# A change to a kernel

A Trainium2 kernel in raw Bass. Each change is traced through the code before it is run; then its result is given, and at the end why.

## The kernel

This version passes the check below. Parts that the changes do not touch are left out, as marked.

~~~python
from contextlib import ExitStack
import concourse.bass as bass
from concourse import mybir
P = 128
WIN = 64
TILES = 4
GE = P * TILES
HEADS, HD = 8, 16
RAD, SPH, HID = 64, 32, 256
EPS = 1e-5
AVG_NEIGHBORS = 16.0
UNROLL = 4
FIRST, LAST = 3, 2
DEG_UNROLL = 2
CHUNK = 4
# ... lines 16 to 22 left out
class Step:
# ... lines 24 to 35 left out
    def slot(self, k):
        return self.c % k
    def round(self, k):
        per_pass = (self.total - self.slot(k) + k - 1) // k
        return self.p * per_pass + self.i * (self.unroll // k) + self.c // k
# ... lines 41 to 44 left out
class MlpSemaphores:
    def __init__(self, sem, sems, w):
        self.s_x = sems(f"s_x_{w}_", 2)
        self.s_hi = sem(f"s_hi_{w}")
        self.s_lo = sem(f"s_lo_{w}")
# ... lines 50 to 62 left out
def at(eng, value):
    return value if isinstance(value, int) else eng.snap(value)
def ds(start, size):
    return bass.DynSlice(start, size)
def build(nc, x, x_pad, src_idx, src_e, dst_e, dst_row, dst_first, cut_e, rad_t, sph_t, w_l0, b_l0, rad_w0, rad_b0,
          rad_w1, rad_b1, sph_w0, sph_b0, sph_w1, sph_b1, wq, wk, wv, out):
    N, D = x.shape
    NB = x_pad.shape[1]
    NP = NB * P
    G = dst_row.shape[0]
    COLS = G * TILES
    WINDOWS = NP // WIN
# ... lines 75 to 78 left out
    CHUNKS = -(-NB // CHUNK)
    XS_DVE = 0, NB * 3 // 10, NB * 6 // 10
    XS_ACT = NB * 6 // 10, NB * 8 // 10, NB
    HI = NP // WIN
    with ExitStack() as ctx:
        def sb(name, shape, dt=F32):
            return ctx.enter_context(nc.sbuf_tensor(name, shape, dt))
        def sem(name):
            return ctx.enter_context(nc.semaphore(name))
        def sems(name, k):
            return [sem(f"{name}{i}") for i in range(k)]
        first_d = nc.dram_tensor("first_d", (1, PAIRS), F32).ap()
        relrow_d = nc.dram_tensor("relrow_d", (G, GE), BF16).ap()
# ... lines 92 to 106 stand in the diff
        prod = sb("prod", [P, 2, TILES * D])
        w_sb = sb("w_sb", [P, 2, TILES * D])
        msg = sb("msg", [P, 2, TILES, D])
        red = sb("red", [P, 2, TILES, HEADS])
        alpha = sb("alpha", [P, 2, TILES, HEADS])
        rel0 = sb("rel0", [P, COLS])
        rel = sb("rel", [P, COLS])
        cut = sb("cut", [P, COLS])
        relrow0 = sb("relrow0", [PAIRS, 2, GE])
        relrow = sb("relrow", [PAIRS, 2, GE], BF16)
# ... lines 117 to 120 left out
        iota_win = sb("iota_win", [P, WIN])
        iota_part = sb("iota_part", [P, 1])
# ... lines 123 to 126 left out
        dinv = sb("dinv", [P, NB])
        deg = sb("deg", [P, NB])
        w_l0_sb = sb("w_l0_sb", [P, D])
        b_l0_sb = sb("b_l0_sb", [P, D])
        wqkv = sb("wqkv", [P, 3 * D])
        w0_raw = sb("w0_raw", [P, 2, HID])
        w0_hi = sb("w0_hi", [P, 2, HID], F32R)
        w0_lo = sb("w0_lo", [P, 2, HID], F32R)
        b0 = sb("b0", [P, 4])
        w1 = sb("w1", [P, 4, D])
        b1_row = sb("b1_row", [1, 3, D])
        b1_parts = sb("b1_parts", [1, 3, TILES * D], BF16)
        b1_bf = sb("b1_bf", [3, TILES * D], BF16)
# ... lines 140 to 145 stand in the diff
        dig_i = sb("dig_i", [P, 2, COLS], I32)
        dig = sb("dig", [P, 2, DEG_STEPS * DEG_COLS], BF16)
        iota_dig = sb("iota_dig", [P, WIN, DEG_COLS], BF16)
        iota_tmp = sb("iota_tmp", [P, WIN, DEG_COLS])
        lo_hot = sb("lo_hot", [P, 2, WIN, DEG_COLS], BF16)
        hi_hot = sb("hi_hot", [P, 2, HI, DEG_COLS], BF16)
        dst_ei = sb("dst_ei", [P, COLS], I32)
        dst_rowi = sb("dst_rowi", [PAIRS, 2, GE], I32)
# ... lines 154 to 161 stand in the diff
        hid_ps = bank[0:4]
        w_ps = bank[4]
        q_ps = bank[5:7]
        sum_ps = bank[7]
        sum1_ps = bank[5:7]
        s_dst = sem("s_dst")
        s_src = sem("s_src")
        s_wts = sem("s_wts")
        s_const = sem("s_const")
        s_first = sem("s_first")
# ... lines 172 to 181 left out
        s_pass1 = sem("s_pass1")
        s_idx1 = sems("s_idx1_", 4)
        s_gath1 = sems("s_gath1_", 4)
        s_hot1 = sem("s_hot1")
        s_sum1 = sem("s_sum1")
        s_acc1 = sem("s_acc1")
        s_conv = sem("s_conv")
        s_row = sem("s_row")
        s_bn = sem("s_bn")
        s_mv = sem("s_mv")
# ... lines 192 to 204 stand in the diff
        s_relrow = sem("s_relrow")
        s_idx2 = sems("s_idx2_", 4)
        s_gath2 = sems("s_gath2_", 4)
        s_rr = sems("s_rr", 2)
        s_qw = sems("s_qw", 2)
        mlp1, mlp2 = MlpSemaphores(sem, sems, 1), MlpSemaphores(sem, sems, 2)
        s_wcopy = sem("s_wcopy")
        s_wstore = sems("s_wstore", 2)
        s_wload = sems("s_wload", 2)
        s_hott = sem("s_hott")
# ... lines 215 to 221 left out
        s_acc2 = sem("s_acc2")
        s_ftr = sem("s_ftr")
        s_frow = sem("s_frow")
        s_fbn = sem("s_fbn")
        s_fmv = sem("s_fmv")
        s_fvar = sem("s_fvar")
        s_fstd = sem("s_fstd")
        s_finv = sem("s_finv")
        s_fshift = sem("s_fshift")
# ... lines 231 to 237 stand in the diff
        @block.sync
        def _(sp):
            sp.dma_start(src_i[:, :], src_e).then_inc(s_src, 16)
            sp.dma_start(base_i[:, :], dst_first).then_inc(s_dst, 16)
            sp.dma_start(dst_ei[:, :], dst_e).then_inc(s_dst, 16)
            sp.dma_start(dst_rowi[:, :, :], dst_row.rearrange("(p j) e -> p j e", j=2)).then_inc(s_dst, 16)
            sp.dma_start(x_raw, x_pad).then_inc(s_wts, 16)
            sp.dma_start(cut[:, :], cut_e).then_inc(s_wts, 16)
            sp.dma_start(w_l0_sb[:, :], w_l0).then_inc(s_wts, 16)
            sp.dma_start(b_l0_sb[:, :], b_l0.partition_broadcast(P)).then_inc(s_wts, 16)
            for j, w in enumerate((wq, wk, wv)):
                sp.dma_start(wqkv[:, j * D:(j + 1) * D], w).then_inc(s_wts, 16)
# ... lines 250 to 253 left out
            for j, b in enumerate((rad_b0, sph_b0)):
                sp.dma_start(b0[:, 2 * j:2 * j + 2], b.rearrange("(c p) -> p c", p=P),
                             allow_slow_non_contiguous=True).then_inc(s_wts, 16)
            for j, w in enumerate((rad_w1, sph_w1)):
                sp.dma_start(w1[:, 2 * j:2 * j + 2, :], w.rearrange("(c p) f -> p c f", p=P)).then_inc(s_wts, 16)
            for j, b in enumerate((rad_b1, sph_b1)):
                sp.dma_start(b1_row[0:1, j, :], b.rearrange("(o f) -> o f", o=1)).then_inc(s_wts, 16)
            sp.wait_ge(s_set, SET.first)
            sp.dma_start(first_d, base_f[0:1, :]).then_inc(s_first, 16)
            sp.wait_ge(s_first, 16)
            sp.dma_start(base_f[:, :], first_d[0, :].partition_broadcast(P)).then_inc(s_firstb, 16)
# ... lines 265 to 276 left out
            def load_features(s, mlp, odd):
                edge = at(sp, (s.n * 2 + odd) * GE)
                if not s.before(2):
                    sp.wait_ge(mlp.s_lo, (s - 2).tick + 1)
                sp.dma_start(xraw[:, s.slot(2), 0, :], rad_t[:, ds(edge, GE)]).then_inc(mlp.s_x[s.slot(2)], 16)
                for j in range(2):
                    sp.dma_start(xraw[j * SPH:(j + 1) * SPH, s.slot(2), 1, :],
                                 sph_t[:, ds(edge, GE)]).then_inc(mlp.s_x[s.slot(2)], 16)
            def load_idx(s, s_idx, s_gath):
                first = at(sp, s.n * 2)
                if not s.before(4):
                    for j in range(2):
                        sp.wait_ge(s_gath[2 * s.slot(2) + j], ((s - 4).round(2) + 1) * 16 * TILES)
                sp.dma_start(idx[:, s.slot(4), :].rearrange("p (j t) -> p j t", j=2),
                             src_idx[:, ds(first, 2), :]).then_inc(s_idx[s.slot(4)], 16)
            def store_weights(s):
                row = at(sp, s.n * P)
                sp.wait_ge(s_wcopy, s.tick + 1)
                sp.dma_start(w_d[ds(row, P), :],
                             w_sb[:, s.slot(2), :]).then_inc(s_wstore[s.slot(2)], 16)
# ... lines 297 to 302 left out
                    store_weights(s - 2)
                    store_weights(s - 1)
                    store_weights(s)
            with sp.Fori(0, n_pass) as p:
                run_steps(sp, PAIRS, sweep1, p)
                sp.wait_ge(s_acc1, p * PAIRS + PAIRS)
                sp.sem_inc(s_sp_pass, 1)
                for j in range(2):
                    sp.wait_ge(s_wstore[j], (p + 1) * 16 * ((PAIRS + 1 - j) // 2))
                    sp.sem_inc(s_sp_pass, 1)
            for c in range(CHUNKS):
# ... lines 314 to 323 stand in the diff
                load_features(s, mlp2, 1)
                row, first = at(sp, s.n * P), at(sp, s.n * 2)
# ... lines 326 to 339 stand in the diff
                             w_d[ds(row, P), :]).then_inc(s_wload[a], 16)
            with sp.Fori(0, n_pass) as p:
                sp.wait_ge(s_pass2, p * 4 + 3)
                sp.dma_start(relrow_d.rearrange("(p j) e -> p j e", j=2), relrow[:, :, :]).then_inc(s_relrow, 16)
                sp.wait_ge(s_relrow, p * 16 + 16)
                run_steps(sp, PAIRS, sweep2, p)
                sp.wait_ge(s_acc2, p * PAIRS + PAIRS)
                sp.sem_inc(s_sp_pass, 1)
            for c in range(CHUNKS):
                sp.wait_ge(s_fnorm, blocks(c)[-1] + 1)
                full = [b for b in blocks(c) if (b + 1) * P <= N]
                if full:
                    sp.dma_start(out[full[0] * P:(full[-1] + 1) * P, :].rearrange("(b p) f -> p b f", p=P),
                                 nodes[:, full[0]:full[-1] + 1, :]).then_inc(s_out, 16)
            if N % P:
                sp.dma_start(out[N // P * P:N, :], nodes[0:N % P, N // P, :]).then_inc(s_out, 16)
            sp.wait_ge(s_out, 16 * (-(-(N // P) // CHUNK) + (1 if N % P else 0)))
        @block.gpsimd
        def _(pool):
            pool.iota(iota_tmp[:, :, :], [[1, WIN], [0, DEG_COLS]], base=0, channel_multiplier=0,
                      allow_small_or_imprecise_dtypes=True).then_inc(s_const, 1)
# ... lines 361 to 372 stand in the diff
            done = [0]
            def step(ins):
                done[0] += 1
                ins.then_inc(s_set, 1)
                return done[0]
            def step_wait(v):
                pool.wait_ge(s_set, v)
            pool.wait_ge(s_dst, 48)
            v = step(pool.tensor_copy(base_f[0:1, :], base_i[:, :]))
            assert v == SET.first, v
# ... lines 383 to 388 left out
            v = step(pool.tensor_tensor(rel[:, :].rearrange("p (g t) -> p g t", t=2 * TILES),
                                        dst_f[:, :].rearrange("p (g t) -> p g t", t=2 * TILES),
                                        base_f[:, :].unsqueeze(2).to_broadcast([P, PAIRS, 2 * TILES]), ALU.subtract))
# ... lines 392 to 395 left out
            for part in range(3):
                step_wait(v)
                v = step(pool.tensor_copy(b1_parts[:, part, :].rearrange("p (t f) -> p t f", t=TILES),
                                          b1_row[:, 2:3, :].to_broadcast([1, TILES, D])))
                if part < 2:
                    step_wait(v)
                    v = step(pool.tensor_tensor(b1_row[:, 2, :], b1_row[:, 2, :], b1_parts[:, part, 0:D], ALU.subtract))
# ... lines 403 to 406 left out
            v = step(pool.tensor_tensor(w0_lo[:, :, :], w0_raw[:, :, :], w0_hi[:, :, :].bitcast(F32), ALU.subtract))
            step_wait(v)
            for j in (1, 3):
                v = step(pool.tensor_tensor(w0_hi[j * SPH:(j + 1) * SPH, 1, :], w0_raw[j * SPH:(j + 1) * SPH, 1, :],
                                            w0_hi[j * SPH:(j + 1) * SPH, 1, :].bitcast(F32), ALU.subtract))
                step_wait(v)
            step(pool.tensor_scalar(wqkv[:, 0:D], wqkv[:, 0:D], 1.0 / (HD ** 0.5 * AVG_NEIGHBORS), None, ALU.mult))
            v = step(pool.tensor_tensor(nodes[:, :, :], x_raw, b_l0_sb[:, :].unsqueeze(1).to_broadcast([P, NB, D]),
# ... lines 415 to 419 left out
            def gather(s, s_idx, s_gath, used, table, width):
                pool.wait_ge(s_idx[s.slot(4)], s.round(4) * 16 + 16)
                for j in range(2):
                    k = 2 * s.slot(2) + j
# ... lines 424 to 426 left out
                    for t in range(TILES):
                        pool.indirect_dma_start(gath[:, k, t * width:(t + 1) * width], None, table,
                                                bass.IndirectOffsetOnAxis(ap=idx[:, s.slot(4), j * TILES + t:j * TILES + t + 1], axis=0)
                                                ).then_inc(s_gath[k], 16)
            def used1(s, j):
                return s_sum1, s.tick + 1
            def used2(s, j):
                return s_msg, s.tick * 2 + j + 1
            with pool.Fori(0, n_pass) as p:
                run_steps(pool, PAIRS, lambda s: gather(s, s_idx1, s_gath1, used1, xs_d, D), p)
# ... lines 437 to 444 stand in the diff
        @block.scalar
        def _(act):
            act.wait_ge(s_pre, PRE.deg)
            act.activation(dinv[:, :], dinv[:, :], ACT.Sqrt).then_inc(s_degp, 1)
            act.wait_ge(s_wts, WEIGHTS)
            act.wait_ge(s_pre, PRE.dinv)
            for b in range(XS_ACT[0], NB):
                act.activation(xs_sb[:, b, :], x_raw[:, b, :], ACT.Copy, scale=dinv[:, b:b + 1]).then_inc(s_xsa, 1)
            act.wait_ge(s_set, SET.all)
            act.wait_ge(s_xsa, NB - XS_ACT[0])
            act.wait_ge(s_pre, PRE.passes)
            n_pass = passes(act)
            def split_hi(s, mlp):
                act.wait_ge(mlp.s_x[s.slot(2)], (s.round(2) + 1) * 48)
                if not s.before(2):
                    act.wait_ge(mlp.s_l1, ((s - 2).tick + 1) * 4)
                act.activation(xsplit[0:RAD, s.slot(2), :, :], xraw[:, s.slot(2), :, :], ACT.Copy).then_inc(mlp.s_hi, 1)
            def silu(s, mlp):
                for c in range(4):
# ... lines 464 to 466 left out
                    act.activation(hid[:, s.slot(2), c, :], hid_ps[c][:, :], ACT.Silu,
                                   bias=b0[:, c:c + 1]).then_inc(mlp.s_silu, 1)
# ... lines 469 to 477 left out
            def sweep1(s):
                activate(s, mlp1)
                act.wait_ge(mlp1.s_w, s.tick + 1)
                if not s.before(2):
                    act.wait_ge(s_wstore[s.slot(2)], ((s - 2).round(2) + 1) * 16)
                act.activation(w_sb[:, s.slot(2), :], w_ps[:, :], ACT.Copy).then_inc(s_wcopy, 1)
            with act.Fori(0, n_pass) as p:
                run_steps(act, PAIRS, sweep1, p)
                for j in range(2):
                    act.wait_ge(s_wstore[j], (p + 1) * 16 * ((PAIRS + 1 - j) // 2))
                act.wait_ge(s_acc1, p * PAIRS + PAIRS)
            def root(c, s_var, s_std):
# ... lines 490 to 525 stand in the diff
        def _(pe):
            def count(s):
                b = s.slot(2)
                pe.wait_ge(s_hot, s.n + 1)
                for t in range(DEG_COLS):
                    one = isinstance(s.n, int)
                    mm = pe.matmul(bank[1][0:WIN, 0:HI], lo_hot[:, b, :, t], hi_hot[:, b, :, t],
                                   start=(one and s.n == 0 and t == 0),
                                   stop=(one and s.n == DEG_STEPS - 1 and t == DEG_COLS - 1),
# ... lines 535 to 541 stand in the diff
            n_pass = passes(pe)
            pe.wait_ge(s_wts, WEIGHTS)
            pe.wait_ge(s_set, SET.all)
            pe.wait_ge(s_b1, 16)
            def layer1(s, mlp):
                b = s.slot(2)
                pe.wait_ge(mlp.s_lo, s.tick + 1)
                for c in range(4):
                    if not s.before(1):
                        pe.wait_ge(mlp.s_silu, (s - 1).tick * 4 + c + 1)
                    m, cols = c // 2, slice((c % 2) * P, (c % 2) * P + P)
                    mm = pe.matmul(hid_ps[c][:, :], w0_hi[:, m, cols], xsplit[:, b, m, :], start=True, stop=(m == 1))
                    if m == 0:
                        mm = pe.matmul(hid_ps[c][:, :], w0_lo[:, m, cols], xsplit[:, b, m, :], start=False, stop=True)
                    mm.then_inc(mlp.s_l1, 1)
            def layer2(s, mlp, s_read, per_step):
                b = s.slot(2)
                if not s.before(1):
                    pe.wait_ge(s_read, s.tick * per_step)
                pe.matmul(w_ps[:, :], ones_bf[:, :], b1_bf[:, :], start=True, stop=False, skip_group_check=True)
                for c in range(4):
                    pe.wait_ge(mlp.s_silu, s.tick * 4 + c + 1)
                    for t in range(TILES):
                        mm = pe.matmul(w_ps[:, t * D:(t + 1) * D], hid[:, b, c, t * P:(t + 1) * P], w1[:, c, :],
                                       start=False, stop=(c == 3), skip_group_check=True)
                mm.then_inc(mlp.s_w, 1)
            def sum1(s):
                b = s.slot(2)
# ... lines 570 to 572 left out
                for j in range(2):
                    k = 2 * b + j
                    pe.wait_ge(s_gath1[k], (s.round(2) + 1) * 16 * TILES)
                    for t in range(TILES):
                        mm = pe.matmul(sum1_ps[b][:, 0:WIN], gath[:, k, t * D:(t + 1) * D],
                                       onehot[:, b, j * TILES + t, :], start=(j == 0 and t == 0),
                                       stop=(j == 1 and t == TILES - 1))
                mm.then_inc(s_sum1, 1)
# ... lines 581 to 591 left out
            def convolve(c):
                if c >= 2:
                    pe.wait_ge(s_row, blocks(c - 2)[-1] + 1)
                for b in blocks(c):
                    at = b % CHUNK * D
                    mm = pe.matmul(bank[c % 2][:, at:at + D], acc[:, b * P:(b + 1) * P], w_l0_sb[:, :],
                                   start=True, stop=True, skip_group_check=True)
                mm.then_inc(s_conv, 1)
            def transpose(c):
                if c >= 2:
                    pe.wait_ge(s_trc, c - 1)
                for b in blocks(c):
                    pe.wait_ge(s_norm, b + 1)
                    at = b % CHUNK * P
                    mm = pe.transpose(bank[2 + c % 2][:, at:at + P], nodes[:, b, :], ident[:, :])
# ... lines 607 to 618 stand in the diff
                if c + 2 < CHUNKS:
                    convolve(c + 2)
                transpose(c)
                if c >= 1:
                    project(c - 1)
            project(CHUNKS - 1)
            pe.wait_ge(s_projc, NB)
# ... lines 626 to 637 stand in the diff
                if j == 0 and not s.before(1):
                    pe.wait_ge(s_acc2, s.tick)
                for t in range(TILES):
                    mm = pe.matmul(sum_ps[:, 0:WIN], msg[:, j, t, :], onehot[:, s.slot(2), j * TILES + t, :],
                                   start=(j == 0 and t == 0), stop=(j == 1 and t == TILES - 1),
                                   skip_group_check=True)
                mm.then_inc(s_sum2, 1)
            def sweep2(s):
                if s.before(1):
                    layer1(s, mlp2)
# ... lines 648 to 664 left out
            for c in range(CHUNKS):
                if c >= 2:
                    pe.wait_ge(s_frow, c - 1)
                for b in blocks(c):
                    at = b % CHUNK * P
                    mm = pe.transpose(bank[c % 2][:, at:at + P], acc[:, b * P:(b + 1) * P], ident[:, :])
                mm.then_inc(s_ftr, 1)
        @block.vector
        def _(dve):
# ... lines 674 to 684 left out
            dve.wait_ge(s_const, 2)
            pre(dve.tensor_copy(iota_dig[:, :, :], iota_tmp[:, :, :]))
            dve.wait_ge(s_src, 16)
            pre(dve.tensor_scalar(dig_i[:, 0, :], src_i[:, :], WIN - 1, None, ALU.bitwise_and))
            v = pre(dve.tensor_scalar(dig_i[:, 1, :], src_i[:, :], WIN.bit_length() - 1, None, ALU.logical_shift_right))
# ... lines 690 to 692 left out
            def hots(s):
                b = s.slot(2)
                if not s.before(2):
                    dve.wait_ge(s_degmm, (s - 2).n + 1)
                for j, (hot, w) in enumerate(((lo_hot, WIN), (hi_hot, HI))):
                    digits = dig[:, j, ds(s.n * DEG_COLS, DEG_COLS)].unsqueeze(1).to_broadcast([P, w, DEG_COLS])
# ... lines 699 to 702 left out
            by_half = bank[1][0:WIN, 0:HI].rearrange("p (b h) -> p h b", h=2)
            pre(dve.tensor_copy(deg[0:WIN, :], by_half[:, 0, :]))
            v = pre(dve.tensor_copy(deg[WIN:P, :], by_half[:, 1, :]))
# ... lines 706 to 714 left out
            v = pre(dve.scalar_tensor_tensor(out=dinv[:, :], in0=deg[:, :], scalar=0.5, in1=dinv[:, :],
                                             op0=ALU.is_gt, op1=ALU.mult))
# ... lines 717 to 719 left out
            for j in range(2):
                own = slice(XS_DVE[j], XS_DVE[j + 1])
                v = pre(dve.tensor_tensor(xs_sb[:, own, :], x_raw[:, own, :],
                                          dinv[:, own].unsqueeze(2).to_broadcast([P, own.stop - own.start, D]),
                                          ALU.mult))
                assert v == PRE.xs + j, v
            v = pre(dve.tensor_scalar(small[:, 0:1], small[:, 0:1], WIN - 0.5, None, ALU.is_gt))
# ... lines 727 to 729 left out
            assert v == PRE.viol, v
            dve.wait_ge(s_viol, 1)
            v = pre(dve.tensor_scalar(small[:, 3:4], bank[0][:, 0:1], 0.5, None, ALU.is_lt))
            pre_wait(v)
            v = pre(dve.tensor_scalar(passes_i[:, :], small[0:1, 3:4], float(1 - WINDOWS), float(WINDOWS),
                                      ALU.mult, ALU.add))
            assert v == PRE.passes, v
            v = pre(dve.tensor_scalar(base_f[:, :], base_f[:, :], small[:, 3:4], None, ALU.mult))
            v_rb = pre(dve.tensor_scalar(small[0:PAIRS, 4:5], relrow0[:, 0, 0:1], small[0:PAIRS, 3:4], None, ALU.mult))
            pre_wait(v)
# ... lines 740 to 746 stand in the diff
            n_pass = passes(dve)
            def start_pass(p, s_pass, rows):
                dve.tensor_scalar(rel[:, :], rel0[:, :], off[:, 0:1], None, ALU.subtract).then_inc(s_pass, 1)
                if rows:
                    dve.tensor_scalar(relrow[:, :, :], relrow0[:, :, :], off[0:PAIRS, 0:1], None,
                                      ALU.subtract).then_inc(s_pass, 1)
                else:
                    dve.tensor_copy(small[:, 6:7], off[:, 0:1]).then_inc(s_pass, 1)
                dve.tensor_scalar(base_i[:, :], base_f[0:1, :], off[0:1, 0:1], None, ALU.add).then_inc(s_pass, 1)
                dve.wait_ge(s_pass, p * 4 + 3)
                dve.tensor_scalar(off[:, :], off[:, :], float(WIN), None, ALU.add).then_inc(s_pass, 1)
                dve.wait_ge(s_pass, p * 4 + 4)
            def one_hot(s):
                at = rel[:, ds(s.n * 2 * TILES, 2 * TILES)].unsqueeze(2).to_broadcast([P, 2 * TILES, WIN])
                nodes_in = iota_win[:, :].unsqueeze(1).to_broadcast([P, 2 * TILES, WIN])
                return dve.tensor_tensor(onehot[:, s.slot(2), :, :], at, nodes_in, ALU.is_equal)
            def split_lo(s, mlp):
                dve.wait_ge(mlp.s_hi, s.tick + 1)
                dve.tensor_tensor(xsplit[RAD:P, s.slot(2), :, :], xraw[:, s.slot(2), :, :],
                                  xsplit[0:RAD, s.slot(2), :, :].bitcast(F32), ALU.subtract).then_inc(mlp.s_lo, 1)
            bases = [None] * UNROLL
            def load_base(s):
                if isinstance(s.n, int):
                    bases[0] = dve.value_load(base_i[0:1, s.n - 1:s.n], min_val=0, max_val=NP - 1)
                elif s.c == FIRST:
                    _, bases[:] = nc.values_load_multi_w_load_instructions(
                        base_i[0:1, ds(s.n - 1, UNROLL)], engines=[mybir.EngineType.DVE], min_val=0, max_val=NP - 1,
# ... lines 774 to 776 left out
            def add_window(s, ps, value, s_sum, s_acc):
# ... lines 778 to 780 left out
                here = acc[:, ds(bases[0], WIN)]
                dve.tensor_tensor(here, here, ps[:, 0:WIN], ALU.add).then_inc(s_acc, 1)
            def sweep1(s):
# ... lines 784 to 793 left out
                if not s.before(1):
                    add_window(s - 1, sum1_ps[(s - 1).slot(2)], s.tick, s_sum1, s_acc1)
                if not s.is_last(2):
                    split_lo(s + 2, mlp1)
                if s.is_last():
                    load_base(s + 1)
                    add_window(s, sum1_ps[s.slot(2)], s.tick + 1, s_sum1, s_acc1)
# ... lines 801 to 804 left out
            def statistics(c, row, s_row, rows_done, s_bn, s_mv):
                own = blocks(c)
                for b in range(own[0], own[-1] + 3):
                    if b in own:
                        row(b)
                    if b - 1 in own:
                        dve.wait_ge(s_row, rows_done(b - 1))
                        dve.bn_stats(stats[:, b - 1, :], nodes[:, b - 1, :]).then_inc(s_bn, 1)
                    if b - 2 in own:
                        dve.wait_ge(s_bn, b - 1)
                        dve.bn_aggr(meanvar[:, b - 2, :], stats[:, b - 2, :]).then_inc(s_mv, 1)
            def variance(c, s_mv, s_var):
                own = slice(blocks(c)[0], blocks(c)[-1] + 1)
                dve.wait_ge(s_mv, own.stop)
                dve.tensor_scalar(rstd[:, own], meanvar[:, own, 1], EPS, None, ALU.add).then_inc(s_var, 1)
            def inverse(c, s_std, s_inv):
                own = slice(blocks(c)[0], blocks(c)[-1] + 1)
                dve.wait_ge(s_std, c + 1)
                dve.reciprocal(rstd[:, own], rstd[:, own]).then_inc(s_inv, 1)
            def layer0_row(b):
                if b % CHUNK == 0:
                    dve.wait_ge(s_conv, b // CHUNK + 1)
                at = b % CHUNK * D
# ... lines 828 to 851 stand in the diff
                def times_k(j):
                    dve.wait_ge(s_gath2[2 * s.slot(2) + j], (s.round(2) + 1) * 16 * TILES)
                    dve.wait_ge(s_q, s.tick * 2 + j + 1)
                    dve.tensor_tensor(prod[:, j, :].rearrange("p (t f) -> p t f", t=TILES), kv[j][:, :, 0, :],
                                      q_ps[j][:, :].rearrange("p (t f) -> p t f", t=TILES), ALU.mult).then_inc(s_qk, 1)
                def times_w(j):
                    dve.wait_ge(s_qk, s.tick * 2 + j + 1)
                    if j == 0:
                        dve.wait_ge(s_wload[s.slot(2)], (s.round(2) + 1) * 16)
                        w = w_sb[:, s.slot(2), :]
# ... lines 862 to 864 left out
                    dve.tensor_tensor(prod[:, j, :], prod[:, j, :], w, ALU.mult).then_inc(s_qkw, 1)
# ... lines 866 to 869 left out
                def times_cutoff(j):
                    weight = cut[:, ds(s.n * 2 * TILES + j * TILES, TILES)].unsqueeze(2).to_broadcast([P, TILES, HEADS])
                    dve.wait_ge(s_red, s.tick * 2 + j + 1)
                    dve.tensor_tensor(alpha[:, j, :, :], red[:, j, :, :], weight, ALU.mult).then_inc(s_al, 1)
                def message(j):
                    a = alpha[:, j, :, :].unsqueeze(3).to_broadcast([P, TILES, HEADS, HD])
                    dve.wait_ge(s_al, s.tick * 2 + j + 1)
                    dve.tensor_tensor(msg[:, j, :, :].rearrange("p t (h d) -> p t h d", d=HD),
                                      kv[j][:, :, 1, :].rearrange("p t (h d) -> p t h d", d=HD), a,
                                      ALU.mult).then_inc(s_msg, 1)
# ... lines 880 to 910 left out
            pre_wait(v_off)
            dve.wait_ge(s_clear, 1)
            with dve.Fori(0, n_pass) as p:
                start_pass(p, s_pass2, True)
                run_steps(dve, PAIRS, sweep2, p)
                dve.wait_ge(s_acc2, p * PAIRS + PAIRS)
            def layer1_row(b):
                if b % CHUNK == 0:
                    c = b // CHUNK
# ... lines 920 to 937 stand in the diff
    xs = 12
    viol = 15
    passes = 17
class SET:
    first = 1
    rel = 4
    b1 = 10
    all = 16
def _pad(a, n, fill):
# ... lines 947 to 950 left out
def kernel(**inputs):
# ... lines 952 to 956 left out
    groups = -(-e // GE)
    groups += groups % 2
    ep, nb = groups * GE, -(-n // P)
# ... lines 960 to 963 left out
    arrays = {
# ... lines 965 to 969 left out
        "dst_row": dst.reshape(groups, GE),
        "dst_first": np.ascontiguousarray(dst.reshape(-1, 2 * GE)[:, 0]).reshape(1, -1),
# ... lines 972 to 981 left out
    args = {k: nc.dram_tensor(f"in_{k}", v.shape, mybir.dt.from_np(v.dtype), kind="ExternalInput").ap()
            for k, v in arrays.items()}
    args["out"] = nc.dram_tensor("out_0", a["x"].shape, F32, kind="ExternalOutput").ap()
# ... lines 985 to 987 left out
~~~

## The check

Each version is built for the chip and then run in the instruction-level simulator with its race detector on. The run must end, and the outputs must be finite and agree with the reference within bounds. A version can fail by a data race, a semaphore race, a deadlock, NaN or inf, wrong values, a read of memory that it has not written, or a refusal by the build. The simulator fills memory that was never written with NaN and refuses most reads of bytes that still belong to an earlier tile.

## Change 1, to the kernel above

~~~diff
--- before.py
+++ after.py
@@ -92,15 +92,15 @@
         xs_d = nc.dram_tensor("xs_d", (NP, D), F32).ap()
         kv_d = nc.dram_tensor("kv_d", (NP, 2 * D), F32).ap()
         w_d = nc.dram_tensor("w_d", (PAIRS * P, TILES * D), F32).ap()
-        q_d = nc.dram_tensor("q_d", (NP + WIN, D), F32).ap()
+        q_d = nc.dram_tensor("q_d", (3, NP + WIN, D), BF16).ap()
         acc = sb("acc", [P, NP + WIN])
         nodes = sb("nodes", [P, NB, D])
         gath = sb("gath", [P, 4, TILES * 2 * D])
         idx = sb("idx", [P, 4, 2 * TILES], I32)
         onehot = sb("onehot", [P, 2, 2 * TILES, WIN])
-        onehot_t = sb("onehot_t", [WIN, 2, GE])
-        relrow_sb = sb("relrow_sb", [WIN, 4, GE], BF16)
-        qwin = sb("qwin", [WIN, 2, D])
+        onehot_t = sb("onehot_t", [P, 2, GE], BF16)
+        relrow_sb = sb("relrow_sb", [P, 4, GE], BF16)
+        qwin = sb("qwin", [P, 2, 2, D], BF16)
         xraw = sb("xraw", [RAD, 2, 2, GE])
         xsplit = sb("xsplit", [P, 2, 2, GE], F32R)
         hid = sb("hid", [P, 2, 4, GE])
@@ -140,6 +140,8 @@
         x_t = sb("x_t", [P, 2, CHUNK * P])
         stats = sb("stats", [P, NB, 6])
         shift = sb("shift", [P, NB])
+        q_parts = sb("q_parts", [P, 2, 3, CHUNK * D], BF16)
+        q_rest = sb("q_rest", [P, CHUNK * D])
         meanvar = sb("meanvar", [P, NB, 2])
         rstd = sb("rstd", [P, NB])
         src_i = sb("src_i", [P, COLS], I32)
@@ -154,8 +156,7 @@
         dst_f = sb("dst_f", [P, COLS])
         xs_sb = gath[:, :, :].rearrange("p a b -> p (a b)")[:, 0:NB * D].rearrange("p (b f) -> p b f", b=NB)
         x_raw = hid[:, :, :, :].rearrange("p a b c -> p (a b c)")[:, 0:NB * D].rearrange("p (b f) -> p b f", b=NB)
-        qkv = gath[:, :, :].rearrange("p (a c) w -> p a (c w)", a=2)[:, :, 0:CHUNK * 3 * D].rearrange(
-            "p a (b f) -> p a b f", b=CHUNK)
+        kv_out = gath[:, :, :].rearrange("p c (b f) -> p c b f", b=CHUNK)
         def blocks(c):
             return range(CHUNK * c, min(NB, CHUNK * (c + 1)))
         bank = [ctx.enter_context(nc.psum_tensor(f"bank{i}", [P, 512], F32)) for i in range(8)]
@@ -192,13 +193,20 @@
         s_var = sem("s_var")
         s_std = sem("s_std")
         s_inv = sem("s_inv")
+        s_shift = sem("s_shift")
         s_norm = sem("s_norm")
         s_clear = sem("s_clear")
         s_tr = sem("s_tr")
         s_trc = sem("s_trc")
+        s_projq = sem("s_projq")
+        s_hi = sem("s_hi")
+        s_rest = sem("s_rest")
+        s_mid = sem("s_mid")
+        s_lo = sem("s_lo")
+        s_qt = sems("s_qt", 2)
         s_proj = sem("s_proj")
         s_projc = sem("s_projc")
-        s_table = sems("s_table", 2)
+        s_kvt = sems("s_kvt", 4)
         s_go = sem("s_go")
         s_sp_pass = sem("s_sp_pass")
         s_pass2 = sem("s_pass2")
@@ -231,7 +239,8 @@
         s_fnorm = sem("s_fnorm")
         s_out = sem("s_out")
         WEIGHTS = 16 * 19
-        TABLES = [32 * ((CHUNKS + 1) // 2) + 16, 32 * (CHUNKS // 2)]
+        def chunks_in(slot, k):
+            return len(range(slot, CHUNKS, k))
         block = ctx.enter_context(nc.Block())
         def passes(eng):
             return eng.value_load(passes_i[0:1, 0:1], min_val=1, max_val=WINDOWS)
@@ -314,10 +323,15 @@
                 n, rows = len(blocks(c)), slice(blocks(c)[0] * P, (blocks(c)[-1] + 1) * P)
                 sp.wait_ge(s_projc, blocks(c)[-1] + 1)
                 sp.dma_start(kv_d[rows, :].rearrange("(b p) f -> p b f", p=P),
-                             qkv[:, c % 2, 0:n, D:3 * D]).then_inc(s_table[c % 2], 16)
-                sp.dma_start(q_d[rows, :].rearrange("(b p) f -> p b f", p=P),
-                             qkv[:, c % 2, 0:n, 0:D]).then_inc(s_table[c % 2], 16)
-            sp.dma_start(q_d[NP:NP + WIN, :], qkv[0:WIN, (CHUNKS - 1) % 2, 0, 0:D]).then_inc(s_table[0], 16)
+                             kv_out[:, c % 4, 0:n, :]).then_inc(s_kvt[c % 4], 16)
+                sp.wait_ge(s_lo, c + 1)
+                for part in range(3):
+                    sp.dma_start(q_d[part, rows, :].rearrange("(b p) f -> p b f", p=P),
+                                 q_parts[:, c % 2, part, 0:n * D].rearrange("p (b f) -> p b f", f=D)
+                                 ).then_inc(s_qt[c % 2], 16)
+                    if c == 1:
+                        sp.dma_start(q_d[part, NP:NP + WIN, :],
+                                     q_parts[0:WIN, 1, part, 0:D]).then_inc(s_qt[1], 16)
             def sweep2(s):
                 a, h = s.slot(2), slice(2 * s.slot(2), 2 * s.slot(2) + 2)
                 load_idx(s, s_idx2, s_gath2)
@@ -326,14 +340,15 @@
                 if not s.before(2):
                     sp.wait_ge(s_hott, (s - 2).tick * 2 + 2)
                 sp.dma_start(relrow_sb[:, h, :],
-                             relrow_d[ds(first, 2), :].partition_broadcast(WIN)).then_inc(s_rr[a], 16)
+                             relrow_d[ds(first, 2), :].partition_broadcast(P)).then_inc(s_rr[a], 16)
                 base = sp.value_load(base_i[0:1, ds(s.n, 1)], min_val=0, max_val=NP - 1)
                 if not s.before(2):
                     sp.wait_ge(s_q, (s - 2).tick * 2 + 2)
                 if s.before(1):
                     for j in range(2):
-                        sp.wait_ge(s_table[j], TABLES[j])
-                sp.dma_start(qwin[:, a, :], q_d[ds(base, WIN), :]).then_inc(s_qw[a], 16)
+                        sp.wait_ge(s_qt[j], 48 * (chunks_in(j, 2) + j))
+                for part, to in enumerate((qwin[0:WIN, a, 0, :], qwin[WIN:2 * WIN, a, 0, :], qwin[0:WIN, a, 1, :])):
+                    sp.dma_start(to, q_d[part, ds(base, WIN), :]).then_inc(s_qw[a], 16)
                 if not s.before(2):
                     sp.wait_ge(s_qkw, (s - 2).tick * 2 + 1)
                 sp.dma_start(w_sb[:, a, :],
@@ -361,12 +376,15 @@
             pool.memset(dig[:, :, COLS:DEG_STEPS * DEG_COLS], 255.0).then_inc(s_const, 1)
             pool.iota(iota_win[:, :], [[1, WIN]], base=0, channel_multiplier=0,
                       allow_small_or_imprecise_dtypes=True).then_inc(s_const, 1)
-            pool.iota(iota_part[:, :], [[0, 1]], base=0, channel_multiplier=1,
-                      allow_small_or_imprecise_dtypes=True).then_inc(s_const, 1)
+            pool.wait_ge(s_const, 3)
+            for j in range(P // WIN):
+                pool.iota(iota_part[j * WIN:(j + 1) * WIN, :], [[0, 1]], base=0, channel_multiplier=1,
+                          allow_small_or_imprecise_dtypes=True).then_inc(s_const, 1)
+            pool.wait_ge(s_const, 5)
             pool.memset(ones[:, :], 1.0).then_inc(s_const, 1)
             pool.memset(ones_bf[:, :], 1.0).then_inc(s_const, 1)
             pool.memset(ident[:, :], 0.0).then_inc(s_const, 1)
-            pool.wait_ge(s_const, 7)
+            pool.wait_ge(s_const, 8)
             pool.affine_select(out=ident[:, :], in_=ident[:, :], compare_op=ALU.not_equal, fill=1.0, base=0,
                                pattern=[[-1, P]], channel_multiplier=1).then_inc(s_const, 1)
             pool.memset(acc[:, :], 0.0).then_inc(s_const, 1)
@@ -437,8 +455,8 @@
                 pool.wait_ge(s_acc1, p * PAIRS + PAIRS)
             pool.wait_ge(s_conv, CHUNKS)
             pool.memset(acc[:, :], 0.0).then_inc(s_clear, 1)
-            for j in range(2):
-                pool.wait_ge(s_table[j], TABLES[j])
+            for j in range(4):
+                pool.wait_ge(s_kvt[j], 16 * chunks_in(j, 4))
             with pool.Fori(0, n_pass) as p:
                 run_steps(pool, PAIRS, lambda s: gather(s, s_idx2, s_gath2, used2, kv_d, 2 * D), p)
                 pool.wait_ge(s_acc2, p * PAIRS + PAIRS)
@@ -490,36 +508,57 @@
                 act.wait_ge(s_var, c + 1)
                 r = rstd[:, blocks(c)[0]:blocks(c)[-1] + 1]
                 act.activation(r, r, ACT.Sqrt).then_inc(s_std, 1)
-            root(0, s_var, s_std)
-            root(1, s_var, s_std)
-            def copy_projections(c):
-                if c >= 2:
-                    act.wait_ge(s_table[c % 2], c // 2 * 32)
+            def scaled(c, s_shift, s_norm):
+                act.wait_ge(s_shift, c + 1)
                 for b in blocks(c):
-                    act.wait_ge(s_proj, b + 1)
-                    act.activation(qkv[:, c % 2, b % CHUNK, :], bank[4 + b % 4][:, 0:3 * D],
-                                   ACT.Copy).then_inc(s_projc, 1)
-            for c in range(CHUNKS):
+                    act.activation(nodes[:, b, :], nodes[:, b, :], ACT.Identity, bias=shift[:, b:b + 1],
+                                   scale=rstd[:, b:b + 1]).then_inc(s_norm, 1)
+            def copy_transposes(c):
                 act.wait_ge(s_tr, c + 1)
                 if c >= 2:
                     act.wait_ge(s_proj, blocks(c - 2)[-1] + 1)
                 cols = slice(0, len(blocks(c)) * P)
                 act.activation(x_t[:, c % 2, cols], bank[2 + c % 2][:, cols], ACT.Copy).then_inc(s_trc, 1)
+            def q_hi(c):
+                cols = slice(0, len(blocks(c)) * D)
+                act.wait_ge(s_projq, c + 1)
+                if c >= 2:
+                    act.wait_ge(s_qt[c % 2], 48 * (c // 2 + c % 2))
+                act.activation(q_parts[:, c % 2, 0, cols], bank[4 + c % 2][:, cols], ACT.Copy).then_inc(s_hi, 1)
+            def q_mid(c):
+                cols = slice(0, len(blocks(c)) * D)
+                act.wait_ge(s_rest, c + 1)
+                act.activation(q_parts[:, c % 2, 1, cols], q_rest[:, cols], ACT.Copy).then_inc(s_mid, 1)
+            def copy_kv(c):
+                if c >= 4:
+                    act.wait_ge(s_kvt[c % 4], c // 4 * 16)
+                for b in blocks(c):
+                    act.wait_ge(s_proj, b + 1)
+                    at = b % 2 * 2 * D
+                    act.activation(kv_out[:, c % 4, b % CHUNK, :], bank[6 + b // 2 % 2][:, at:at + 2 * D],
+                                   ACT.Copy).then_inc(s_projc, 1)
+            root(0, s_var, s_std)
+            root(1, s_var, s_std)
+            scaled(0, s_shift, s_norm)
+            for c in range(CHUNKS + 1):
+                if c < CHUNKS:
+                    copy_transposes(c)
                 if c >= 1:
-                    copy_projections(c - 1)
+                    q_hi(c - 1)
+                if c + 1 < CHUNKS:
+                    scaled(c + 1, s_shift, s_norm)
+                if c >= 1:
+                    copy_kv(c - 1)
+                    q_mid(c - 1)
                 if c + 2 < CHUNKS:
                     root(c + 2, s_var, s_std)
-            copy_projections(CHUNKS - 1)
             with act.Fori(0, n_pass) as p:
                 run_steps(act, PAIRS, lambda s: activate(s, mlp2), p)
                 act.wait_ge(s_acc2, p * PAIRS + PAIRS)
             root(0, s_fvar, s_fstd)
             root(1, s_fvar, s_fstd)
             for c in range(CHUNKS):
-                act.wait_ge(s_fshift, c + 1)
-                for b in blocks(c):
-                    act.activation(nodes[:, b, :], nodes[:, b, :], ACT.Identity, bias=shift[:, b:b + 1],
-                                   scale=rstd[:, b:b + 1]).then_inc(s_fnorm, 1)
+                scaled(c, s_fshift, s_fnorm)
                 if c + 2 < CHUNKS:
                     root(c + 2, s_fvar, s_fstd)
         @block.tensor
@@ -535,7 +574,7 @@
                                    skip_group_check=True)
                 mm.then_inc(s_degmm, 1)
             run_steps(pe, DEG_STEPS, count, unroll=DEG_UNROLL)
-            pe.wait_ge(s_const, 8)
+            pe.wait_ge(s_const, 9)
             pe.wait_ge(s_pre, PRE.viol)
             pe.matmul(bank[0][:, 0:1], ones[:, :], small[:, 2:3], start=True, stop=True).then_inc(s_viol, 1)
             pe.wait_ge(s_pre, PRE.passes)
@@ -607,12 +646,19 @@
                 mm.then_inc(s_tr, 1)
             def project(c):
                 pe.wait_ge(s_trc, c + 1)
+                if c >= 2:
+                    pe.wait_ge(s_rest, c - 1)
+                for b in blocks(c):
+                    at = b % CHUNK * P
+                    mm = pe.matmul(bank[4 + c % 2][:, at:at + D], x_t[:, c % 2, at:at + P], wqkv[:, 0:D],
+                                   start=True, stop=True, skip_group_check=True)
+                mm.then_inc(s_projq, 1)
                 for b in blocks(c):
                     if b >= 4:
                         pe.wait_ge(s_projc, b - 3)
-                    at = b % CHUNK * P
-                    pe.matmul(bank[4 + b % 4][:, 0:3 * D], x_t[:, c % 2, at:at + P], wqkv[:, :],
-                              start=True, stop=True).then_inc(s_proj, 1)
+                    at, to = b % CHUNK * P, b % 2 * 2 * D
+                    pe.matmul(bank[6 + b // 2 % 2][:, to:to + 2 * D], x_t[:, c % 2, at:at + P], wqkv[:, D:3 * D],
+                              start=True, stop=True, skip_group_check=True).then_inc(s_proj, 1)
             convolve(0)
             convolve(1)
             for c in range(CHUNKS):
@@ -626,12 +672,15 @@
             def expand_q(s, j):
                 pe.wait_ge(s_hott, s.tick * 2 + j + 1)
                 if j == 0:
-                    pe.wait_ge(s_qw[s.slot(2)], (s.round(2) + 1) * 16)
+                    pe.wait_ge(s_qw[s.slot(2)], (s.round(2) + 1) * 48)
                 if not s.before(1):
                     pe.wait_ge(s_qk, (s - 1).tick * 2 + j + 1)
                 for t in range(TILES):
-                    mm = pe.matmul(q_ps[j][:, t * D:(t + 1) * D], onehot_t[:, j, t * P:(t + 1) * P],
-                                   qwin[:, s.slot(2), :], start=True, stop=True, skip_group_check=True)
+                    to, edges = q_ps[j][:, t * D:(t + 1) * D], slice(t * P, (t + 1) * P)
+                    pe.matmul(to, onehot_t[:, j, edges], qwin[:, s.slot(2), 0, :], start=True, stop=False,
+                              skip_group_check=True)
+                    mm = pe.matmul(to, onehot_t[0:WIN, j, edges], qwin[0:WIN, s.slot(2), 1, :], start=False, stop=True,
+                                   skip_group_check=True)
                 mm.then_inc(s_q, 1)
             def sum2(s, j):
                 pe.wait_ge(s_msg, s.tick * 2 + j + 1)
@@ -740,7 +789,7 @@
             pre(dve.tensor_tensor(by_pair(rel0[:, :]), by_pair(dst_f[:, :]), pair_bcast(base_f[:, :]), ALU.subtract))
             pre_wait(v_rb)
             pre(dve.tensor_scalar(relrow0[:, :, :], relrow0[:, :, :], small[0:PAIRS, 4:5], None, ALU.subtract))
-            dve.wait_ge(s_const, 9)
+            dve.wait_ge(s_const, 10)
             dve.wait_ge(s_set, SET.all)
             v = pre(dve.memset(off[:, :], 0.0))
             pre_wait(v)
@@ -828,24 +877,40 @@
                 dve.scalar_tensor_tensor(out=nodes[:, b, :], in0=bank[b // CHUNK % 2][:, at:at + D],
                                          scalar=dinv[:, b:b + 1], in1=nodes[:, b, :],
                                          op0=ALU.mult, op1=ALU.add).then_inc(s_row, 1)
-            def normalise(c):
+            def scale_and_shift(c, s_std, s_inv, s_shift):
+                own = slice(blocks(c)[0], blocks(c)[-1] + 1)
                 inverse(c, s_std, s_inv)
                 dve.wait_ge(s_inv, c + 1)
-                for b in blocks(c):
-                    dve.tensor_scalar(nodes[:, b, :], nodes[:, b, :], meanvar[:, b, 0:1], rstd[:, b:b + 1],
-                                      ALU.subtract, ALU.mult).then_inc(s_norm, 1)
-            for c in range(CHUNKS):
+                dve.scalar_tensor_tensor(out=shift[:, own], in0=meanvar[:, own, 0], scalar=-1.0, in1=rstd[:, own],
+                                         op0=ALU.mult, op1=ALU.mult).then_inc(s_shift, 1)
+            def split_q(c):
+                cols = slice(0, len(blocks(c)) * D)
+                dve.wait_ge(s_hi, c + 1)
+                if c >= 1:
+                    dve.wait_ge(s_lo, c)
+                dve.tensor_tensor(q_rest[:, cols], bank[4 + c % 2][:, cols], q_parts[:, c % 2, 0, cols],
+                                  ALU.subtract).then_inc(s_rest, 1)
+                dve.wait_ge(s_mid, c + 1)
+                dve.tensor_tensor(q_parts[:, c % 2, 2, cols], q_rest[:, cols], q_parts[:, c % 2, 1, cols],
+                                  ALU.subtract).then_inc(s_lo, 1)
+            for c in range(2):
                 statistics(c, layer0_row, s_row, lambda b: b + 1, s_bn, s_mv)
                 variance(c, s_mv, s_var)
+            scale_and_shift(0, s_std, s_inv, s_shift)
+            for c in range(CHUNKS + 1):
+                if c + 2 < CHUNKS:
+                    statistics(c + 2, layer0_row, s_row, lambda b: b + 1, s_bn, s_mv)
+                    variance(c + 2, s_mv, s_var)
+                if c + 1 < CHUNKS:
+                    scale_and_shift(c + 1, s_std, s_inv, s_shift)
                 if c >= 1:
-                    normalise(c - 1)
-            normalise(CHUNKS - 1)
+                    split_q(c - 1)
             v_off = pre(dve.memset(off[:, :], 0.0))
             def one_hot_t(s, j):
                 dve.wait_ge(s_rr[s.slot(2)], (s.round(2) + 1) * 16)
                 if not s.before(1):
                     dve.wait_ge(s_q, (s - 1).tick * 2 + j + 1)
-                dve.tensor_scalar(onehot_t[:, j, :], relrow_sb[:, 2 * s.slot(2) + j, :], iota_part[0:WIN, :], None,
+                dve.tensor_scalar(onehot_t[:, j, :], relrow_sb[:, 2 * s.slot(2) + j, :], iota_part[:, :], None,
                                   ALU.is_equal).then_inc(s_hott, 1)
             def sweep2(s):
                 kv = [gath[:, 2 * s.slot(2) + j, :].rearrange("p (t c f) -> p t c f", t=TILES, c=2) for j in range(2)]
@@ -920,18 +985,12 @@
                     rows = nodes[:, b:blocks(c)[-1] + 1, :].rearrange("p b f -> p (b f)")
                     dve.wait_ge(s_ftr, c + 1)
                     dve.tensor_tensor(rows, rows, bank[c % 2][:, 0:len(blocks(c)) * D], ALU.add).then_inc(s_frow, 1)
-            def scale_and_shift(c):
-                own = slice(blocks(c)[0], blocks(c)[-1] + 1)
-                inverse(c, s_fstd, s_finv)
-                dve.wait_ge(s_finv, c + 1)
-                dve.scalar_tensor_tensor(out=shift[:, own], in0=meanvar[:, own, 0], scalar=-1.0, in1=rstd[:, own],
-                                         op0=ALU.mult, op1=ALU.mult).then_inc(s_fshift, 1)
             for c in range(CHUNKS):
                 statistics(c, layer1_row, s_frow, lambda b: b // CHUNK + 1, s_fbn, s_fmv)
                 variance(c, s_fmv, s_fvar)
                 if c >= 1:
-                    scale_and_shift(c - 1)
-            scale_and_shift(CHUNKS - 1)
+                    scale_and_shift(c - 1, s_fstd, s_finv, s_fshift)
+            scale_and_shift(CHUNKS - 1, s_fstd, s_finv, s_fshift)
 class PRE:
     deg = 7
     dinv = 11
~~~

### Trace

1. Hunks in order.
   - `q_d` becomes three bf16 planes. `onehot_t`, `relrow_sb` and `qwin` grow to 128 partitions, with `onehot_t` and `qwin` in bf16.
   - `q_parts` and `q_rest` are new.
   - `qkv` becomes `kv_out`, four slots over `gath`.
   - Semaphores `s_shift`, `s_projq`, `s_hi`, `s_rest`, `s_mid`, `s_lo`, `s_qt`, `s_kvt` are added; `s_table` and `TABLES` go.
   - SP stores kv and three q planes per chunk, plus a tail when `c == 1`. sweep2 loads three q windows and broadcasts `relrow_d` to P.
   - Pool makes `iota_part` in two halves, so the `s_const` counts shift, and it waits on `s_kvt`.
   - ACT normalises layer 0, writes the first two q parts and copies kv.
   - PE splits the projection: q to `bank[4 + c % 2]`, kv to `bank[6 + b // 2 % 2]`. `expand_q` uses two matmuls.
   - DVE gets `split_q` and a shared `scale_and_shift`.

2. Does `s_const` still count right? `iota_tmp` 1, `dig` 2, `iota_win` 3, the two halves 4 and 5, `ones` 6, `ones_bf` 7, `ident` 8, the select 9, `acc` 10. The waits 3, 5, 8, PE 9 and DVE 10 agree. Waits inside the lines left out cannot be checked.

3. Are the `s_qt` totals right? Each chunk adds 48 to slot `c % 2`, and the tail adds 48 to slot 1.
   - `q_hi` waits `48 * (c // 2 + c % 2)`: c=2 gives 48 (chunk 0), c=3 gives 96 (chunk 1 and tail), c=4 gives 96 (chunks 0 and 2).
   - sweep2 waits `48 * (chunks_in(j, 2) + j)`, the full total of each slot.
   - All are complete totals, so no partial DMA count can satisfy them. The tail reads `q_parts[0:WIN, 1, part, 0:D]` after `s_lo` reaches 2, and every part is written by then.

4. Is `kv_out` safe over `gath`? Its shape is 4 slots of 4 blocks of 256 floats, which is exactly 4*1024. Chunk 4 waits `s_kvt[0]` at `4 // 4 * 16` = 16, the store of chunk 0. ACT has already waited `s_acc1`, which follows the pass-1 gathers and sums. Pool waits all of `s_kvt` before gathering into those bytes again. This closes.

5. Can the new chain deadlock? Take iteration c=2.
   - PE runs `convolve(4)`, then `transpose(2)`, which needs `s_norm` of chunk 2 from ACT's `scaled(2)` in iteration 1. That needs DVE's `scale_and_shift(2)`, which stands before `split_q(0)` in iteration 1.
   - PE then runs `project(1)`. Blocks 4 to 7 wait `s_projc` 1 to 4, from `copy_kv(0)` in ACT's iteration 1.
   - ACT in iteration 2 runs `copy_transposes(2)` and `q_hi(1)`, both fed by those.
   - DVE's `split_q(1)` waits `s_mid` 2. ACT gives it after `scaled(3)` and `copy_kv(1)`; `scaled(3)` needs only a DVE shift issued before that split.
   - `root(4)` needs `variance(4)`, earlier in the same DVE iteration.
   - `project(3)` waits `s_rest` 2, given in DVE iteration 2. No cycle appears.

6. Do the q parts race? `q_hi` writes part 0 and `s_hi` orders DVE. DVE writes `q_rest` and `s_rest` orders ACT's part 1. `s_mid` orders DVE's part 2. The next `q_rest` write waits `dve.wait_ge(s_lo, c)`, and ACT's read ended before `s_mid`. Bank `4 + c % 2` is rewritten only after `s_rest` reaches c-1, so both its readers are done.

7. Is the q arithmetic right? `onehot_t` holds the same pattern in both halves only if `iota_part` runs 0..63 twice. Each iota covers one 64-partition slice with `base=0`, counted from that slice. `qwin` has hi at 0:64 and mid at 64:128 of column set 0, and lo at 0:64 of set 1. K=128 sums hi and mid, and the second matmul adds lo. `start=True` clears bits over the bank, but each t finishes its pair before the next t starts, so earlier t values stay. The wait `(s.round(2) + 1) * 48` matches three DMAs. `qwin[64:128, a, 1]` is never read.

8. Are operands legal, and is memory enough? Both matmul operands are bf16, the pointer scalar is fp32, and DVE takes only one PSUM input in `split_q`. Growth is 6144+2048-2048 = 6144 bytes per partition. The total cannot be formed because NB is not printed, and the growth is small.

9. Does sweep2 reuse banks 4 and 5 too early? PE waits only `s_projc` NB, while DVE reads the q banks. `layer2` needs `s_silu`, hence `layer1`, hence `mlp.s_lo` from a DVE instruction issued after the last `split_q` had its `s_mid`. `expand_q` needs `s_qw`, hence `s_qt` and `s_lo`. Both follow the read.

10. What of kv banks 6 and 7? `to = b % 2 * 2 * D` puts blocks 0 and 1 into bank 6 (columns 0:256 and 256:512), blocks 2 and 3 into bank 7, and block 4 into bank 6 again. The old code gave each block its own bank, `4 + b % 4`. Is PE kept out of bank 6 while ACT reads it?
    - PE writes block 0 and increments `s_proj` to 1. It then writes block 1 with no wait, since `if b >= 4` is false.
    - ACT's `act.wait_ge(s_proj, b + 1)` lets it read block 0 at 1. Nothing orders that read against the write of block 1 in the same bank and quadrants.
    - Later, block 4 waits `s_projc` 1, so it may write bank 6 columns 0:256 while ACT copies block 1 from columns 256:512.

11. Does an accident of order save it? In early chunks ACT runs `q_hi` and four `scaled` activations before `copy_kv`, so PE may be past the pair. In the last two ACT iterations `scaled` is absent, because `c + 1 < CHUNKS` is false. In iteration CHUNKS, ACT does only `q_hi`, released by `s_projq`, of at most 512 columns, before `copy_kv`. Meanwhile PE starts the fp32 kv matmuls of the last chunk. Where the chunk has a second block in the bank, ACT's read of the first block can fall on PE's write of the second. No semaphore separates them in any chunk. The Trainium skill's PSUM page states that a TensorE write and a ScalarE read in one bank and quadrant collide even at disjoint columns, and that guarding must be by bank and quadrant, not by address.

12. Do other shared banks have the same hole? `convolve`, `transpose` and the q projection increment once per chunk, after the whole bank is written, and their rewrites wait for the readers. Only kv is signalled per block with two blocks to a bank.

13. Weighing. Counts, buffers, order and arithmetic close. The one fault found is the unordered PE write and ACT read in banks 6 and 7. The bytes are disjoint, so the forecast depends on bank conflicts being judged, as the check's race category suggests. The forecast is a PSUM bank conflict between the projection of block b+1 and the copy of block b.

Verdict before the run: it fails with a data race (chance of passing: 36 in 100).

### Result

The version failed with a data race.

~~~text
PsumBankConflict: PSUM bank conflict (core 0): Activation READ(bank6) and the earlier PE WRITE(bank6) both use PSUM bank 6, partitions 0-31, and nothing orders them: the earlier instruction is PE instruction #3978 and engine Activation is only synchronized with PE instructions through #3977.
Prior Instruction I-3530 :  PE Matmult out=[dt.float32@bank6_set+256:[[512, 128], [1, 256]]] in=[dt.float32@wqkv_set+128:[[384, 128], [1, 256]], dt.float32@x_t_set+128:[[1024, 128], [1, 128]]] start_tensor_calc=True stop_tensor_calc=True tile_size=(128, 128) tile_position=(0, 0)  update:S[s_proj]++1
Current Instruction I-2228 : ACT Activation wait:S[s_proj]>=1 out=[dt.float32@gath_set:[[4096, 128], [1, 256]]] in=[dt.float32@bank6_set:[[512, 128], [1, 256]], 0, 1, 0] func=ActivationFunctionType.Copy  update:S[s_projc]++1
~~~

## Trying a fix

Step 10 found this. I-3530 is PE writing block 1 at bank6 offset 256; I-2228 is ACT's copy of block 0, released by s_proj>=1. PE #3977 is likely block 0's projection, #3978 block 1's. Both directions need a guard per pair of blocks.

~~~diff
--- before.py
+++ after.py
@@ -534,5 +534,5 @@
                     act.wait_ge(s_kvt[c % 4], c // 4 * 16)
                 for b in blocks(c):
-                    act.wait_ge(s_proj, b + 1)
+                    act.wait_ge(s_proj, min(b | 1, blocks(c)[-1]) + 1)
                     at = b % 2 * 2 * D
                     act.activation(kv_out[:, c % 4, b % CHUNK, :], bank[6 + b // 2 % 2][:, at:at + 2 * D],
@@ -656,5 +656,5 @@
                 for b in blocks(c):
                     if b >= 4:
-                        pe.wait_ge(s_projc, b - 3)
+                        pe.wait_ge(s_projc, b // 2 * 2 - 2)
                     at, to = b % CHUNK * P, b % 2 * 2 * D
                     pe.matmul(bank[6 + b // 2 % 2][:, to:to + 2 * D], x_t[:, c % 2, at:at + P], wqkv[:, D:3 * D],
~~~

ACT now reads a kv bank only after both its blocks are written, or the lone last block if NB is odd. PE rewrites it only after both copies: block 4 waits for 2, block 6 for 4. Each count is reached by copies of the previous chunk, so no cycle arises. Sweep 2 was probably never reached; its split-q loads and mixed-height matmuls are the main remaining risk, and look sound. Chance of passing: 85 in 100.

The patched version passed the check.

The run bears out the cause: the bank 6 conflict is gone, and the check passes to its end, sweep 2 included; the patched version was not run on a chip. The patch cures the fault, each bank changing hands by pair. It gives up copying one block while its pair's second is projected, which the shared bank forbids anyway. The `s_projc` hunk closes step 10's second hole, but no run tested it alone.

## Why change 1 failed

Two engines may not access one PSUM bank in the same 32-partition quadrant at the same time, so each access of one has to be ordered before or after each access of the other. Here every projection and every copy covers all four quadrants, and handing the bank over whole, as the patch does, is one such order. The Trainium skill's PSUM page measures TensorE writes against ScalarE reads colliding at disjoint columns, with status 1004 and wrong read data. Before the change each block had its own bank, `4 + b % 4`, so the per-block counts were enough. A run on a chip would be exposed whenever the two overlap; this kernel was not run there.

The trace in hindsight. The forecast of failure was right, and steps 10 and 11 decided it.

Step 9 gives a wrong ground for bank 4: `layer2` writes `w_ps` with its bias matmul before its first wait on `mlp.s_silu`. What holds that write back is PE's own order, since `sweep2` opens with `layer1(s, mlp2)` in its first step and that waits for `mlp.s_lo`. Recounted: `s_const` reaches 10; the `s_qt` waits of 48, 96 and 96 hold; `q_parts` 6144, `q_rest` 2048 and the net saving of 2048 give 6144 bytes.

Step 8 could not form the space total, and step 2 left unseen waits open; both versions built and the patched version passed, which settles them for the simulator. Step 13 made the forecast depend on whether bank conflicts over disjoint bytes are judged; the message answers that they are.

To carry over. When a change packs several matmul outputs into one PSUM bank, check that in each quadrant every matmul write into that bank is ordered before or after every access to it by another engine; disjoint columns do not separate two engines.
